# A change to a kernel

A Trainium2 kernel in Tile for eight cores. Each change is traced through the code before it is run; then its result is given, and at the end why.

## The inputs

From the reference program:

~~~python
kernel_name = 'mk_early_fusion_d1_tok_img1024_r4_447c3b'
~~~

The reference program's inputs, by name, type and shape, before any split over the cores:

~~~text
x: bfloat16 [16, 512, 256, 4]
txt: bfloat16 [16, 128, 256]
L0_tok_weight: bfloat16 [256, 4]
L0_tok_weighted_sum: bfloat16 [256, 256]
L0_attn_ln_g: bfloat16 [256]
L0_attn_ln_b: bfloat16 [256]
L0_attn_Wq: bfloat16 [256, 256]
L0_attn_bq: bfloat16 [256]
L0_attn_Wk: bfloat16 [256, 256]
L0_attn_bk: bfloat16 [256]
L0_attn_Wv: bfloat16 [256, 256]
L0_attn_bv: bfloat16 [256]
L0_attn_Wo: bfloat16 [256, 256]
L0_attn_bo: bfloat16 [256]
L0_ffn_router_w: bfloat16 [8, 256]
L0_ffn_w1: bfloat16 [8, 256, 1024]
L0_ffn_b1: bfloat16 [8, 1024]
L0_ffn_w2: bfloat16 [8, 1024, 256]
L0_ffn_b2: bfloat16 [8, 256]
~~~

## The kernel

This version passes the check below.

~~~python
import numpy as np
import concourse.bass as bass
import concourse.tile as tile
from concourse import mybir
from concourse.replica_groups import get_dma_mask_from_physical, logical_to_physical_core_id
AF = mybir.ActivationFunctionType
ALU = mybir.AluOpType
AX = mybir.AxisListType
F32 = mybir.dt.float32
BF = mybir.dt.bfloat16
F16 = mybir.dt.float16
I32 = mybir.dt.int32
U32 = mybir.dt.uint32
PSUM = bass.MemoryType.PSUM
DRAM = bass.MemoryType.DRAM
ENG = mybir.EngineType
NC = 8
NG = 3
TILES = ((("t", 0), ("t", 1), ("x", 0), ("x", 1)), (("x", 2), ("x", 3), ("x", 4), ("x", 5)), (("x", 6), ("x", 7)))
TT = tuple(len(t) for t in TILES)
TM = max(TT)
NF = 2
FT = (((0, 0), (0, 1), (0, 2), (0, 3), (1, 0), (1, 1)), ((1, 2), (1, 3), (2, 0), (2, 1)))
FN = tuple(len(t) for t in FT)
R = 256
E = 8
EPS = 1e-5
CAP = 1920.0
MAGIC = float(0x5F3759DF)
def input_shard_spec():
    ax = ("core_a", "core_b", "hbm")
    return {"x": (None, ax, None, None), "txt": (None, ax, None)}
def _consts():
    p = np.arange(128)
    t, b = p // 16, p % 16
    cols = {}
    cols["negid"] = -np.eye(128)
    cols["lstr"] = p[:, None] < p[None, :]
    cols["ones"] = np.ones((128, 128))
    cols["sb"] = b[:, None] == b[None, :]
    cols["st"] = (b[:, None] == b[None, :]) & (t[:, None] < t[None, :])
    cols["ind"] = b[:, None] == np.arange(16)[None, :]
    lb = np.zeros((128, 128))
    lb[0:16] = np.arange(16)[:, None] < b[None, :]
    bt = np.zeros((128, 128))
    bt[0:16] = np.arange(16)[:, None] == b[None, :]
    cols["lb"] = lb
    cols["bt"] = bt
    cols["hm"] = p[:, None] // 16 == np.arange(8)[None, :]
    names, off, parts = {}, 0, []
    for k, v in cols.items():
        names[k] = (off, v.shape[1])
        off += v.shape[1]
        parts.append(v.astype(np.float32))
    packed = np.concatenate(parts, 1).astype(np.float32)
    cm = np.zeros((8, 16, 8), np.float32)
    for c in range(8):
        cm[c] = (np.arange(8) < c)[None, :]
    return names, packed, cm.reshape(8, 128)
def kernel(tc, ins, outs):
    nc = tc.nc
    out = outs[0]
    names, packed, cmt = _consts()
    d_packed = nc.inline_tensor(packed.astype(np.float16), name="c_packed")
    d_ident = nc.inline_tensor(np.eye(128, dtype=np.float16), name="c_ident")
    d_cm = nc.inline_tensor(cmt, name="c_cm")
    from contextlib import ExitStack
    with ExitStack() as st:
        W = st.enter_context(tc.tile_pool(name="w", bufs=1))
        WE = st.enter_context(tc.tile_pool(name="we", bufs=1))
        A = st.enter_context(tc.tile_pool(name="a", bufs=1))
        L = st.enter_context(tc.tile_pool(name="l", bufs=2))
        PT = st.enter_context(tc.tile_pool(name="pt", bufs=2, space=PSUM))
        PM = st.enter_context(tc.tile_pool(name="pm", bufs=3, space=PSUM))
        FM = st.enter_context(tc.tile_pool(name="fm", bufs=3, space=PSUM))
        DR = st.enter_context(tc.tile_pool(name="dr", bufs=1, space=DRAM))
        nc.scalar.preload_act_table_set("exp_and_others")
        ident = W.tile([128, 128], F16, name="ident")
        nc.scalar.dma_start(ident[:], d_ident[:, :])
        identb = W.tile([128, 128], BF, name="identb")
        nc.vector.tensor_copy(identb[:], ident[:])
        x = ins["x"]
        txt = ins["txt"]
        xt = {}
        def load_tile(g, j, eng):
            a = j % 2
            kind, n = TILES[g][j - a]
            t0 = 8 * n
            if kind == "x":
                t = L.tile([128, 1024], BF, name="xin", bufs=8)
                eng.dma_start(t[:], x[:, t0:t0 + 16, :, :].rearrange("b (t a) i d -> a t b (i d)", a=2)[a])
            else:
                t = L.tile([128, 256], BF, name="junk")
                eng.dma_start(t[:], txt[:, t0:t0 + 16, :].rearrange("b (t a) d -> a t b d", a=2)[a])
            xt[g, j] = t
        wsum = W.tile([128, 2, 256], BF, name="wsum")
        wtk = W.tile([128, 2, 4], BF, name="wtk")
        nc.sync.dma_start(wsum[:], ins["L0_tok_weighted_sum"][:, :].rearrange("(k p) i -> p k i", p=128))
        nc.scalar.dma_start(wtk[:], ins["L0_tok_weight"][:, :].rearrange("(k p) d -> p k d", p=128))
        for j in (2, 3, 0, 1):
            load_tile(0, j, nc.sync if j % 2 == 0 else nc.scalar)
        QBs = [[W.tile([128, 8, 128 * TM], F16, name=f"QB{i}{m}") for m in range(2)] for i in range(2)]
        def zero(eng, t, n):
            for f in range(0, n, 2 * 2304):
                eng.memset(t[:, f:min(n, f + 2 * 2304)].bitcast(F32), 0.0)
        zero(nc.gpsimd, QBs[0][1][:].rearrange("p a b -> p (a b)"), 4096)
        cst = W.tile([128, packed.shape[1]], F16, name="cst")
        nc.gpsimd.dma_start(cst[:], d_packed[:, :])
        cn = {k: cst[:, o:o + n] for k, (o, n) in names.items()}
        vec = W.tile([16, 128], BF, name="vec")
        for i, nm in enumerate(["ln_g", "ln_b", "bq", "bk", "bv"]):
            nc.gpsimd.dma_start(vec[2 * i:2 * i + 2, :], ins["L0_attn_" + nm][:].rearrange("(k f) -> k f", k=2))
        wqkvo = {}
        for i, nm in enumerate("qkvo"):
            t = L.tile([128, 2, 256], BF, name="ys", bufs=4)
            (nc.scalar if i % 2 == 0 else nc.sync).dma_start(t[:], ins["L0_attn_W" + nm][:, :].rearrange("(k p) e -> p k e", p=128))
            wqkvo[nm] = t
        for g in (1, 2):
            for j in range(TT[g]):
                load_tile(g, j, nc.sync)
        rw = W.tile([8, 256], BF, name="rw")
        nc.gpsimd.dma_start(rw[:], ins["L0_ffn_router_w"][:, :])
        bo = W.tile([1, 256], BF, name="bo")
        nc.gpsimd.dma_start(bo[:], ins["L0_attn_bo"][:].rearrange("(a f) -> a f", a=1))
        KMs = [W.tile([128, 2, 2, 1152], F16, name=f"KM{i}") for i in range(2)]
        V1 = [W.tile([128, TT[g], 16, 17], F16, name=f"V1{g}") for g in range(NG)]
        zero(nc.vector, KMs[0][:].rearrange("p a b c -> p (a b c)"), 4608)
        for g in range(NG):
            nc.gpsimd.memset(V1[g][:, :, :, 16:17], 1.0)
        zero(nc.gpsimd, KMs[1][:].rearrange("p a b c -> p (a b c)"), 4608)
        zero(nc.gpsimd, QBs[1][1][:].rearrange("p a b -> p (a b)"), 4096)
        sel = W.tile([128, TM, 256], F16, name="sel")
        nc.gpsimd.tensor_copy(sel[:], ident[:, 1:1 + TM].unsqueeze(2).to_broadcast([128, TM, 256]))
        cTs = [W.tile([128, 128], F16, name=f"cT{g}") for g in range(NG)]
        for t in cTs:
            nc.gpsimd.memset(t[:], 0.0)
        b12 = W.tile([128, 1280], BF, name="b12")
        nc.gpsimd.memset(b12[:].bitcast(F32), 0.0)
        nc.gpsimd.dma_start(b12[0:8, 0:1024], ins["L0_ffn_b1"][:, :])
        nc.gpsimd.dma_start(b12[0:8, 1024:1280], ins["L0_ffn_b2"][:, :])
        pid = nc.sync.partition_id()
        cmask = W.tile([16, 8], F32, name="cmask")
        nc.sync.dma_start(cmask[:], d_cm[bass.ds(pid, 1), :].rearrange("a (p f) -> (a p) f", p=16))
        wex = {}
        def load_w(e, w, gate=None):
            w1v = w[:, 0:2048].rearrange("p (k f) -> p k f", k=2)
            w2v = w[:, 2048:4096].rearrange("p (c d) -> p c d", c=8)
            if gate is not None:
                nc.vector.tensor_copy(w[:, 2047:2049], gate)
            nc.sync.dma_start(w1v, ins["L0_ffn_w1"][e, :, :].rearrange("(k p) f -> p k f", p=128))
            nc.sync.dma_start(w2v, ins["L0_ffn_w2"][e, :, :].rearrange("(c p) d -> p c d", p=128))
            wex[e] = (w1v, w2v)
        for e in range(2):
            load_w(e, WE.tile([128, 4096], BF, name=f"wx{e}"))
        islot = W.tile([128, E * R // 2], F16, name="islot")
        nc.gpsimd.iota(islot[:], pattern=[[1, E * R // 2]], base=0, channel_multiplier=0, allow_small_or_imprecise_dtypes=True)
        rev = W.tile([128, 8], F32, name="rev")
        nc.gpsimd.iota(rev[:], pattern=[[-1, 8]], base=8, channel_multiplier=0, allow_small_or_imprecise_dtypes=True)
        yTs = [W.tile([128, 2, R], BF, name=f"yT{i}") for i in range(2)]
        for t in yTs:
            nc.gpsimd.memset(t[:], 0.0)
        hm = W.tile([128, 8], F32, name="hm")
        w2a = L.tile([128, 2, 256, 4], F16, name="hT")
        for k in range(2):
            nc.vector.tensor_tensor(
                w2a[:, k, :, :], wsum[:, k, :].unsqueeze(2).to_broadcast([128, 256, 4]),
                wtk[:, k, :].unsqueeze(1).to_broadcast([128, 256, 4]), ALU.mult)
        w2t = L.tile([128, 8, 256], F16, name="hT")
        for k in range(2):
            pt = FM.tile([128, 8, 128], F16, name="fm")
            for c in range(8):
                nc.tensor.transpose(pt[:, c, :], w2a[:, k, :, :].rearrange("p i d -> p (i d)")[:, 128 * c:128 * c + 128], ident[:])
            nc.scalar.copy(w2t[:, :, 128 * k:128 * k + 128], pt[:])
        bias = W.tile([128, 3, 2], F32, name="bias")
        bq4 = W.tile([128, 2], F32, name="bq4")
        woh = W.tile([128, 2, 256], F16, name="woh")
        rwT = W.tile([128, 2, 8], F16, name="rwT")
        wf = {}
        def prep():
            nc.vector.tensor_copy(hm[:], cn["hm"])
            pt = FM.tile([128, 16], BF, name="fm")
            nc.tensor.transpose(pt[:, 0:10], vec[0:10, :], identb[0:10, 0:10])
            vT = W.tile([128, 16], F32, name="vT")
            nc.vector.tensor_copy(vT[:, 0:10], pt[:, 0:10])
            vTb = W.tile([128, 16], BF, name="vTb")
            nc.vector.tensor_copy(vTb[:, 0:10], pt[:, 0:10])
            for nm in "qkv":
                t = W.tile([128, 2, 256], F16, name="wf" + nm)
                for k in range(2):
                    nc.vector.tensor_scalar(out=t[:, k, :], in0=wqkvo[nm][:, k, :], scalar1=vT[:, k:k + 1], scalar2=None, op0=ALU.mult)
                wf[nm] = t
            pb = FM.tile([128, 8], F32, name="fm")
            for ni, nm in enumerate("qkv"):
                for m in range(2):
                    for k in range(2):
                        nc.tensor.matmul(pb[:, 2 * ni + m:2 * ni + m + 1], lhsT=wqkvo[nm][:, k, 128 * m:128 * m + 128],
                                         rhs=vTb[:, 2 + k:3 + k], start=(k == 0), stop=(k == 1))
            nc.vector.tensor_tensor(bias[:].rearrange("p a b -> p (a b)"), pb[:, 0:6], vT[:, 4:10], ALU.add)
            nc.vector.tensor_scalar(out=bq4[:], in0=bias[:, 0, :], scalar1=0.25, scalar2=None, op0=ALU.mult)
            bvh = W.tile([128, 2], F16, name="bvh")
            nc.vector.tensor_copy(bvh[:], bias[:, 2, :])
            nc.vector.tensor_copy(woh[:], wqkvo["o"][:])
            yield
            pbo = FM.tile([1, 256], F32, name="fm")
            for m in range(2):
                nc.tensor.matmul(pbo[:], lhsT=bvh[:, m:m + 1], rhs=woh[:, m, :], start=(m == 0), stop=(m == 1))
            bof = W.tile([1, 256], F16, name="bof")
            nc.vector.tensor_tensor(bof[:], pbo[:], bo[:], ALU.add)
            nc.gpsimd.tensor_copy(sel[0:1, :, :], bof[:].unsqueeze(1).to_broadcast([1, TM, 256]))
            pt = FM.tile([128, 2, 8], BF, name="fm")
            for k in range(2):
                nc.tensor.transpose(pt[:, k, :], rw[:, 128 * k:128 * k + 128], identb[0:8, 0:8])
            nc.vector.tensor_copy(rwT[:], pt[:])
            yield
        lgj = W.tile([128, sum(FN), 8], F32, name="lgj")
        cpj = W.tile([128, sum(FN)], F32, name="cpj")
        cntl = W.tile([16, NF, 2, 8], F32, name="cntl")
        nc.gpsimd.memset(cntl[:], 0.0)
        yd = [DR.tile([E * R, 256], BF, name=f"yd{g}") for g in range(NF)]
        rb2 = W.tile([128, 4096], BF, name="rb2")
        rbuf = {}
        st_g = [dict() for _ in range(NG)]
        st_f = [dict() for _ in range(NF)]
        X3 = [A.tile([128, FN[f], 256], BF, name=f"x3b{f}") for f in range(NF)]
        PLG = [A.tile([128, FN[f], 8], F32, name=f"plg{f}") for f in range(NF)]
        def fkind(f, i):
            c, j = FT[f][i]
            return TILES[c][j]
        def rsqrt(eng, y, v, n):
            t = L.tile([128, n], F32, name=f"nt{n}")
            eng.tensor_scalar(out=y.bitcast(I32), in0=v.bitcast(I32), scalar1=-0.5, scalar2=MAGIC, op0=ALU.mult, op1=ALU.add)
            for _ in range(2):
                if eng is nc.vector:
                    eng.scalar_tensor_tensor(out=t[:], in0=y, scalar=-0.5, in1=y, op0=ALU.mult, op1=ALU.mult)
                    eng.tensor_tensor(t[:], t[:], v, ALU.mult)
                    eng.scalar_tensor_tensor(out=y, in0=t[:], scalar=1.5, in1=y, op0=ALU.add, op1=ALU.mult)
                else:
                    eng.tensor_tensor(t[:], y, y, ALU.mult)
                    eng.tensor_tensor(t[:], t[:], v, ALU.mult)
                    eng.tensor_scalar(out=t[:], in0=t[:], scalar1=-0.5, scalar2=1.5, op0=ALU.mult, op1=ALU.add)
                    eng.tensor_tensor(y, y, t[:], ALU.mult)
        def chain(g):
            S = st_g[g]
            T = TT[g]
            NP = T // 2
            N = 128 * T
            def mmt(shape, dt):
                return FM.tile(shape, dt, name="fm") if S.get("alt") else PM.tile(shape, dt, name="mm")
            def trt(shape, dt):
                return FM.tile(shape, dt, name="fm") if S.get("alt") else PT.tile(shape, dt, name="tr")
            h = A.tile([128, T, 256], F16, name=f"h{g}")
            stt = A.tile([128, T, 6], F32, name=f"st{g}")
            mv = A.tile([128, T, 2], F32, name=f"mv{g}")
            for j in range(T):
                if TILES[g][j][0] == "t":
                    nc.vector.tensor_copy(h[:, j, :], xt[g, j][:])
                    nc.vector.bn_stats(stt[:, j, :], xt[g, j][:])
                else:
                    pt = trt([128, 8, 128], BF)
                    for c in range(8):
                        nc.tensor.transpose(pt[:, c, :], xt[g, j][:, 128 * c:128 * c + 128], identb[:])
                    xT = L.tile([128, 8, 128], BF, name="xT")
                    if j % 2 == 0 and g == 0:
                        nc.vector.tensor_copy(xT[:], pt[:])
                    else:
                        nc.scalar.copy(xT[:], pt[:])
                    ph = mmt([128, 256], F32)
                    for c in range(8):
                        nc.tensor.matmul(ph[:], lhsT=xT[:, c, :], rhs=w2t[:, c, :], start=(c == 0), stop=(c == 7))
                    nc.vector.bn_stats(stt[:, j, :], ph[:])
                    nc.scalar.copy(h[:, j, :], ph[:])
                nc.vector.bn_aggr(mv[:, j, :], stt[:, j, :])
                yield "tok"
            ve = A.tile([128, 2, T], F32, name=f"ve{g}")
            eng = nc.vector if g == 0 else nc.gpsimd
            eng.tensor_scalar(out=ve[:, 1, :], in0=mv[:, :, 1], scalar1=1.0 + EPS, scalar2=EPS * EPS, op0=ALU.mult, op1=ALU.add)
            eng.tensor_scalar(out=ve[:, 0, :], in0=mv[:, :, 1], scalar1=EPS, scalar2=None, op0=ALU.add)
            rr = A.tile([128, 2, T], F32, name=f"rr{g}")
            rsqrt(eng, rr[:].rearrange("p a b -> p (a b)"), ve[:].rearrange("p a b -> p (a b)"), 2 * T)
            yield "ln1"
            zT = A.tile([128, 2, N], F16, name=f"zT{g % 2}")
            for pr_ in range(NP):
                z = L.tile([128, 2, 256], F16, name="z")
                for u in range(2):
                    i = 2 * pr_ + u
                    nc.vector.tensor_scalar(out=z[:, u, :], in0=h[:, i, :], scalar1=mv[:, i, 0:1], scalar2=rr[:, 1, i:i + 1], op0=ALU.subtract, op1=ALU.mult)
                pt = trt([128, 2, 256], F16)
                for u in range(2):
                    for k in range(2):
                        nc.tensor.transpose(pt[:, k, 128 * u:128 * u + 128], z[:, u, 128 * k:128 * k + 128], ident[:])
                if pr_ == 0:
                    nc.vector.tensor_copy(zT[:, :, 256 * pr_:256 * pr_ + 256], pt[:])
                else:
                    nc.scalar.copy(zT[:, :, 256 * pr_:256 * pr_ + 256], pt[:])
                yield "z"
            qT = A.tile([128, 2, N], F16, name=f"qT{g % 2}")
            QB = [QBs[g % 2][m][:, :, 0:N] for m in range(2)]
            S["QB"] = QB
            for m in (1, 0):
                for c0 in range(0, N, 512):
                    cw = min(512, N - c0)
                    pi = mmt([128, cw], F32)
                    for k in range(2):
                        nc.tensor.matmul(pi[:], lhsT=wf["q"][:, k, 128 * m:128 * m + 128], rhs=zT[:, k, c0:c0 + cw], start=(k == 0), stop=(k == 1))
                    nc.scalar.activation(qT[:, m, c0:c0 + cw], pi[:], AF.Identity, scale=0.25, bias=bq4[:, m:m + 1])
                for hh in range(8):
                    if m == 0 and g < 2:
                        nc.vector.tensor_scalar(out=QB[0][:, hh, :], in0=qT[:, m, :], scalar1=hm[:, hh:hh + 1], scalar2=None, op0=ALU.mult)
                    else:
                        nc.sync.dma_start(QB[m][16 * hh:16 * hh + 16, hh, :], qT[16 * hh:16 * hh + 16, m, :])
                yield "q"
            cc6 = L.tile([128, 8], F16, name="cc6")
            nc.gpsimd.memset(cc6[:], 1.0)
            nc.vector.scalar_tensor_tensor(out=cc6[:, 1:1 + T], in0=mv[:, :, 0], scalar=-1.0, in1=rr[:, 0, :], op0=ALU.mult, op1=ALU.mult)
            r1p = A.tile([128, T], F32, name=f"r1p{g}")
            nc.vector.tensor_scalar(out=r1p[:], in0=rr[:, 0, :], scalar1=1.0, scalar2=None, op0=ALU.add)
            sm2 = A.tile([128, 2, T], F32, name=f"sm2{g}")
            mn2 = A.tile([128, T], F32, name=f"mn2{g}")
            def keys(p_):
                KM = KMs[p_ % 2]
                for m in range(2):
                    pk = mmt([128, 256], F32)
                    for k in range(2):
                        nc.tensor.matmul(pk[:], lhsT=wf["k"][:, k, 128 * m:128 * m + 128], rhs=zT[:, k, 256 * p_:256 * p_ + 256], start=(k == 0), stop=(k == 1))
                    dg = KM[:, m, :, :].rearrange("p a (j c) -> p a j c", c=144)[:, :, :, 0:16]
                    src = pk[:].rearrange("p (a j b) -> p a j b", a=2, j=8)
                    nc.scalar.activation(dg, src, AF.Identity, bias=bias[:, 1, m:m + 1])
            def vals(p_):
                pv = mmt([128, 2, 256], F32)
                for u in range(2):
                    a = 2 * p_ + u
                    for k in range(2):
                        nc.tensor.matmul(pv[:, u, :], lhsT=zT[:, k, 128 * a:128 * a + 128], rhs=wf["v"][:, k, :], start=(k == 0), stop=(k == 1))
                nc.scalar.copy(V1[g][:, 2 * p_:2 * p_ + 2, :, 0:16], pv[:].rearrange("p u (h d) -> p u h d", h=16))
            keys(0)
            yield "k"
            r2 = A.tile([128, T], F32, name=f"r2{g}")
            def pair(p_):
                sl = slice(2 * p_, 2 * p_ + 2)
                KM = KMs[p_ % 2]
                ps = mmt([128, 2, 2, 128], F32)
                for u in range(2):
                    a = 2 * p_ + u
                    for m in range(2):
                        for j in range(8):
                            nc.tensor.matmul(ps[:, u, m, :].rearrange("p (h s) -> p h s", h=8), lhsT=KM[:, m, u, 128 * j:128 * j + 128],
                                             rhs=QB[m][:, :, 128 * a + 16 * j:128 * a + 16 * j + 16], start=(j == 0 and m == 0 and u == 0), stop=(j == 7), skip_group_check=True)
                sc = L.tile([128, 4, 128], F16, name="sc")
                nc.scalar.copy(sc[:], ps[:].rearrange("p u m c -> p (u m) c"))
                if p_ + 1 < NP:
                    keys(p_ + 1)
                yield "s1"
                pt = trt([128, 4, 128], F16)
                for um in range(4):
                    nc.tensor.transpose(pt[:, um, :], sc[:, um, :], ident[:])
                vals(p_)
                mx = L.tile([128, 4, 8], F16, name="mx")
                nc.vector.tensor_reduce(mx[:], pt[:].rearrange("p m (t q) -> p m t q", t=8), axis=AX.X, op=ALU.max)
                mxb = L.tile([128, 4, 8, 16], F16, name="mxb")
                nc.vector.tensor_copy(mxb[:], mx[:].unsqueeze(3).to_broadcast([128, 4, 8, 16]))
                yield "s2a"
                for um in range(4):
                    nc.tensor.matmul(ps[:, um // 2, um % 2, :], lhsT=mxb[:, um, :, :].rearrange("p t q -> p (t q)"), rhs=cn["negid"], start=False, stop=True, skip_group_check=True)
                Ex = L.tile([128, 2, 16, 16], F16, name="Ex")
                nc.scalar.activation(Ex[:], ps[:].rearrange("p u m (h s) -> p u (m h) s", h=8), AF.Exp)
                EB = L.tile([128, 2, 16, 128], F16, name="EB")
                for t in range(8):
                    if t < 6:
                        nc.vector.tensor_scalar(out=EB[:, :, :, 16 * t:16 * t + 16], in0=Ex[:], scalar1=hm[:, t:t + 1], scalar2=None, op0=ALU.mult)
                    else:
                        nc.scalar.activation(EB[:, :, :, 16 * t:16 * t + 16], Ex[:], AF.Copy, scale=hm[:, t:t + 1])
                if p_ == 0:
                    pt = trt([8, 128], F16)
                    nc.tensor.transpose(pt[:], cc6[:], ident[:])
                    nc.vector.tensor_copy(cTs[g][0:8, :], pt[:])
                yield "s2b"
                on = L.tile([128, 2, 16, 16], F16, name="on")
                for u in range(2):
                    a = 2 * p_ + u
                    po = mmt([128, 16, 17], F32)
                    for hh in range(16):
                        nc.tensor.matmul(po[:, hh, :], lhsT=EB[:, u, hh, :], rhs=V1[g][:, a, hh, :], start=True, stop=True)
                    rc = L.tile([128, 16], F32, name="rc")
                    nc.vector.reciprocal(rc[:], po[:, :, 16])
                    nc.vector.tensor_tensor(on[:, u], po[:, :, 0:16], rc[:].unsqueeze(2).to_broadcast([128, 16, 16]), ALU.mult)
                yield "o1"
                pt = trt([128, 2, 2, 128], F16)
                for u in range(2):
                    for m in range(2):
                        nc.tensor.transpose(pt[:, u, m, :], on[:, u].rearrange("p h d -> p (h d)")[:, 128 * m:128 * m + 128], ident[:])
                oT = L.tile([128, 2, 2, 128], F16, name="oT")
                nc.scalar.copy(oT[:], pt[:])
                yield "o2a"
                pw = mmt([128, 2, 256], F32)
                for u in range(2):
                    a = 2 * p_ + u
                    nc.tensor.matmul(pw[:, u, :], lhsT=cTs[g][:], rhs=sel[:, a, :], start=True, stop=False)
                    for m in range(2):
                        nc.tensor.matmul(pw[:, u, :], lhsT=oT[:, u, m, :], rhs=woh[:, m, :], start=False, stop=(m == 1))
                for u in range(2):
                    a = 2 * p_ + u
                    nc.vector.scalar_tensor_tensor(out=h[:, a, :], in0=h[:, a, :], scalar=r1p[:, a:a + 1], in1=pw[:, u, :], op0=ALU.mult, op1=ALU.add, accum_out=sm2[:, 0, a:a + 1])
                for u in range(2):
                    a = 2 * p_ + u
                    junk = L.tile([128, 256], BF, name="junk")
                    nc.scalar.activation(junk[:], h[:, a, :], AF.Square, accum_out=sm2[:, 1, a:a + 1])
                yield "o2b"
                ve2 = L.tile([128, 2], F32, name="ve2")
                eng = nc.gpsimd if g == 0 else nc.vector
                eng.tensor_scalar(out=mn2[:, sl], in0=sm2[:, 0, sl], scalar1=1.0 / 256, scalar2=None, op0=ALU.mult)
                eng.tensor_scalar(out=ve2[:], in0=sm2[:, 1, sl], scalar1=1.0 / 256, scalar2=EPS, op0=ALU.mult, op1=ALU.add)
                msq = L.tile([128, 2], F32, name="msq")
                eng.tensor_tensor(msq[:], mn2[:, sl], mn2[:, sl], ALU.mult)
                eng.tensor_tensor(ve2[:], ve2[:], msq[:], ALU.subtract)
                rsqrt(eng, r2[:, sl], ve2[:], 2)
                yield "x0"
                x3 = L.tile([128, 2, 256], F16, name="x3")
                for u in range(2):
                    i = 2 * p_ + u
                    nc.vector.tensor_scalar(out=x3[:, u, :], in0=h[:, i, :], scalar1=mn2[:, i:i + 1], scalar2=r2[:, i:i + 1], op0=ALU.subtract, op1=ALU.mult)
                f, i0 = next((f, FT[f].index((g, 2 * p_))) for f in range(NF) if (g, 2 * p_) in FT[f])
                nc.gpsimd.tensor_copy(X3[f][:, i0:i0 + 2, :], x3[:])
                yield "x1a"
                pt = trt([128, 2, 2, 128], F16)
                for u in range(2):
                    for k in range(2):
                        nc.tensor.transpose(pt[:, u, k, :], x3[:, u, 128 * k:128 * k + 128], ident[:])
                x3T = L.tile([128, 2, 2, 128], F16, name="x3T")
                nc.scalar.copy(x3T[:], pt[:])
                yield "x1b"
                pl = mmt([128, 2, 8], F32)
                for u in range(2):
                    for k in range(2):
                        nc.tensor.matmul(pl[:, u, :], lhsT=x3T[:, u, k, :], rhs=rwT[:, k, :], start=(k == 0), stop=(k == 1))
                nc.vector.tensor_copy(PLG[f][:, i0:i0 + 2, :], pl[:])
                yield "x1c"
            S["pair"] = pair
            S["h"] = h
            yield "ready"
        def route(g):
            S = st_f[g]
            T = FN[g]
            plg = PLG[g]
            def mmt(shape, dt):
                return PM.tile(shape, dt, name="mm")
            revb = rev[:].unsqueeze(1).to_broadcast([128, T, 8])
            mxl = L.tile([128, T], F32, name=f"mxl{g}")
            nc.vector.tensor_reduce(mxl[:], plg[:], axis=AX.X, op=ALU.max)
            mxlb = mxl[:].unsqueeze(2).to_broadcast([128, T, 8])
            oh = L.tile([128, T, 8], F32, name=f"oh0{g}")
            nc.vector.tensor_tensor(oh[:], plg[:], mxlb, ALU.is_equal)
            nc.vector.tensor_tensor(oh[:], oh[:], revb, ALU.mult)
            am = L.tile([128, T], F32, name=f"am{g}")
            nc.vector.tensor_reduce(am[:], oh[:], axis=AX.X, op=ALU.max)
            ohb = A.tile([128, T, 8], F16, name=f"ohb{g}")
            nc.vector.tensor_tensor(ohb[:], revb, am[:].unsqueeze(2).to_broadcast([128, T, 8]), ALU.is_equal)
            lg = lgj[:, sum(FN[:g]):sum(FN[:g + 1]), :]
            nc.vector.tensor_tensor(lg, plg[:], mxlb, ALU.subtract)
            pr = mmt([128, T + 1, 8], F32)
            nc.tensor.matmul(pr[:, 0:T, :], lhsT=cn["lstr"], rhs=ohb[:], start=True, stop=False, skip_group_check=True)
            for sh in range(1, T + 1):
                nc.tensor.matmul(pr[:, sh:T + 1, :], lhsT=cn["ones"], rhs=ohb[:, 0:T + 1 - sh, :], start=False, stop=(sh == T), skip_group_check=True)
            ne = A.tile([128, 8], I32, name=f"ne{g}")
            nc.vector.tensor_scalar(out=ne[:], in0=pr[:, T, :], scalar1=1.0, scalar2=float(R), op0=ALU.max, op1=ALU.min)
            es = L.tile([128, T], F32, name=f"es{g}")
            nc.vector.tensor_scalar(out=es[:], in0=am[:], scalar1=-float(R), scalar2=8.0 * R, op0=ALU.mult, op1=ALU.add)
            rk8 = L.tile([128, T, 8], F32, name=f"rk8{g}")
            rk = L.tile([128, T], F32, name=f"rk{g}")
            nc.vector.tensor_tensor(rk8[:], pr[:, 0:T, :], ohb[:], ALU.mult)
            nc.vector.tensor_reduce(rk[:], rk8[:], axis=AX.X, op=ALU.add)
            sid2 = A.tile([128, 2, T], F32, name=f"sid2{g}")
            nc.vector.tensor_scalar(out=sid2[:, 0, :], in0=rk[:], scalar1=float(R) - 0.5, scalar2=8192.0, op0=ALU.is_ge, op1=ALU.mult)
            nc.vector.tensor_tensor(rk[:], es[:], rk[:], ALU.add)
            nc.vector.tensor_tensor(sid2[:, 0, :], sid2[:, 0, :], rk[:], ALU.add)
            nc.vector.tensor_scalar(out=sid2[:, 1, :], in0=sid2[:, 0, :], scalar1=-4.0 * R, scalar2=None, op0=ALU.add)
            sidu = A.tile([128, T], U32, name=f"sidu{g}")
            nc.vector.tensor_copy(sidu[:], sid2[:, 0, :])
            S["ne"], S["sid2"], S["sidu"], S["ohb"], S["lg"] = ne, sid2, sidu, ohb, lg
            pc = mmt([16, 2, 8], F32)
            for sg, kind in enumerate("xt"):
                js = [j for j in range(T) if fkind(g, j)[0] == kind]
                for j in js:
                    nc.tensor.matmul(pc[:, sg, :], lhsT=cn["ind"], rhs=ohb[:, j, :], start=(j == js[0]), stop=(j == js[-1]))
                if js:
                    nc.vector.tensor_copy(cntl[:, g, sg, :], pc[:, sg, :])
        def chosen(g0, g1):
            t0, t1 = sum(FN[:g0]), sum(FN[:g1])
            lg = lgj[:, t0:t1, :]
            nc.scalar.activation(lg, lg, AF.Tanh, scale=0.5)
            dn = L.tile([128, t1 - t0, 8], F32, name=f"dn{t0}")
            nc.vector.tensor_scalar(out=dn[:], in0=lg, scalar1=-1.0, scalar2=1.0, op0=ALU.mult, op1=ALU.add)
            nc.vector.reciprocal(dn[:], dn[:])
            nc.vector.scalar_tensor_tensor(out=lg, in0=lg, scalar=1.0, in1=dn[:], op0=ALU.add, op1=ALU.mult)
            cp = cpj[:, t0:t1]
            nc.vector.tensor_reduce(cp, lg, axis=AX.X, op=ALU.add)
            nc.vector.reciprocal(cp, cp)
            for g in range(g0, g1):
                st_f[g]["cp"] = cpj[:, sum(FN[:g]):sum(FN[:g + 1])]
        wide = []
        def ffn(g, order):
            S = st_f[g]
            T = FN[g]
            ne = S["ne"]
            x3 = X3[g]
            Pc = {}
            def build_p(hf):
                for i in range(T):
                    P = L.tile([128, 4, R], BF, name="xin", bufs=8)
                    nc.vector.tensor_scalar(out=P[:].rearrange("p e r -> p (e r)"), in0=islot[:], scalar1=S["sid2"][:, hf, i:i + 1], scalar2=None, op0=ALU.is_equal)
                    Pc[hf, i] = P
            def dispatch(n):
                e = order[n]
                if n == 2:
                    build_p(1)
                rv = nc.tensor.value_load(ne[0:1, e:e + 1])
                sr = nc.tensor.shape_register(e)
                nc.tensor.move_shape([sr], [[(1, rv)]])
                ra = nc.scalar.value_load(ne[0:1, e:e + 1])
                sa = nc.scalar.shape_register(e)
                nc.scalar.move_shape([sa], [[(1, ra), (R, 2)]])
                sb = nc.tensor.shape_register(8 + e)
                nc.tensor.move_shape([sb], [[(0, rv)]])
                px = FM.tile([128, 2, R], F32, name="fm") if not wide else PM.tile([128, 2, R], F32, name="mm")
                for k in range(2):
                    for i in range(T):
                        nc.tensor.matmul(px[:, k, :].shape_from_register(sr), lhsT=x3[:, i, 128 * k:128 * k + 128],
                                         rhs=Pc[e // 4, i][:, e % 4, :].shape_from_register(sr), start=(i == 0), stop=(i == T - 1))
                xs = L.tile([128, 2, R], BF, name="xs")
                nc.scalar.activation(xs[:].shape_from_register(sa), px[:].shape_from_register(sa), AF.Copy)
                return e, xs, sr, sb, sa
            def flush(e, yT):
                pt = FM.tile([128, 2, 256], BF, name="fm") if not wide else PT.tile([128, 2, 256], BF, name="tr")
                for s in range(2):
                    for k in range(2):
                        nc.tensor.transpose(pt[:, s, 128 * k:128 * k + 128], yT[:, k, 128 * s:128 * s + 128], identb[:])
                ys = L.tile([128, 2, 256], BF, name="ys", bufs=4)
                nc.scalar.copy(ys[:], pt[:])
                nc.sync.dma_start(yd[g][R * e:R * e + R, :].rearrange("(s p) d -> p s d", p=128), ys[:])
            def mm1(e, xs, sr, sb, sa, hT, h4):
                w1t = wex[e][0]
                for q in (2 * h4, 2 * h4 + 1):
                    ph = FM.tile([128, 2, R], F32, name="fm")
                    for cc in range(2):
                        c = 2 * q + cc
                        o = ph[:, cc, :].shape_from_register(sr)
                        nc.tensor.matmul(o, lhsT=b12[:, 128 * c:128 * c + 128], rhs=identb[:, e:e + 1].to_broadcast([128, R]).shape_from_register(sb), start=True, stop=False)
                        for k in range(2):
                            nc.tensor.matmul(o, lhsT=w1t[:, k, 128 * c:128 * c + 128], rhs=xs[:, k, :].shape_from_register(sr), start=False, stop=(k == 1))
                    nc.scalar.activation(hT[:, 2 * q:2 * q + 2, :].shape_from_register(sa), ph[:].shape_from_register(sa), AF.Gelu)
            def mm2(n, e, sr, sb, sa, hT):
                w2e = wex[e][1]
                py = FM.tile([128, 2, R], F32, name="fm") if not wide else PM.tile([128, 2, R], F32, name="mm")
                for k in range(2):
                    o = py[:, k, :].shape_from_register(sr)
                    nc.tensor.matmul(o, lhsT=b12[:, 1024 + 128 * k:1152 + 128 * k], rhs=identb[:, e:e + 1].to_broadcast([128, R]).shape_from_register(sb), start=True, stop=False)
                    for c in range(8):
                        nc.tensor.matmul(o, lhsT=w2e[:, c, 128 * k:128 * k + 128], rhs=hT[:, c, :].shape_from_register(sr), start=False, stop=(c == 7))
                yT = yTs[n % 2]
                nc.scalar.activation(yT[:].shape_from_register(sa), py[:].shape_from_register(sa), AF.Copy)
                return (e, yT)
            build_p(0)
            yield
            cur = dispatch(0)
            yield
            prev = None
            for n in range(8):
                e, xs, sr, sb, sa = cur
                hT = L.tile([128, 8, R], BF, name="hT")
                mm1(e, xs, sr, sb, sa, hT, 0)
                if prev is not None:
                    pend = mm2(*prev)
                mm1(e, xs, sr, sb, sa, hT, 1)
                yield
                if n < 7:
                    cur = dispatch(n + 1)
                if prev is not None:
                    flush(*pend)
                prev = (n, e, sr, sb, sa, hT)
                yield
            flush(*mm2(*prev))
            yg = A.tile([128, T, 256], BF, name=f"x3b{g}")
            for i in range(T):
                nc.gpsimd.indirect_dma_start(out=yg[:, i, :], out_offset=None, in_=yd[g][:, :],
                                             in_offset=bass.IndirectOffsetOnAxis(ap=S["sidu"][:, i:i + 1], axis=0))
            S["yg"] = yg
        cnta = W.tile([16, NC, 16 * NF], F32, name="cnta")
        allb = W.tile([128, 8], F16, name="allb")
        nc.gpsimd.memset(allb[:], 0.0)
        base = W.tile([128, NF, 2, 8], F16, name="base")
        nc.gpsimd.memset(base[:], 0.0)
        def exchange():
            with tc.collective(replica_groups=[list(range(8))], shared_outs=[cnta[:]], sems=1) as cc:
                (rv,) = cc.sems
                inc = cc.remote_dma_broadcast_einops(cnta[:], cntl[:].rearrange("p a b e -> p (a b e)"), remote_sem=rv, repeat="R p f -> S p R f")
                cc.wait_inc(rv, inc, acquire=[cnta[:]])
            tot = W.tile([16, 2, 8, NC], F32, name="tot")
            v = cnta[:].rearrange("p c (g s e) -> p g s e c", g=NF, s=2)
            nc.vector.tensor_tensor(tot[:], v[:, 0], v[:, 1], ALU.add)
            for g in range(2, NF):
                nc.vector.tensor_tensor(tot[:], tot[:], v[:, g], ALU.add)
            sm = W.tile([16, 2, 8], F32, name="sm")
            nc.vector.tensor_reduce(sm[:], tot[:], axis=AX.X, op=ALU.add)
            nc.vector.tensor_tensor(allb[0:16, :], sm[:, 0, :], sm[:, 1, :], ALU.add)
            nc.vector.tensor_tensor(tot[:].rearrange("p s e c -> p (s e) c"), tot[:].rearrange("p s e c -> p (s e) c"),
                                    cmask[:].unsqueeze(1).to_broadcast([16, 16, 8]), ALU.mult)
            pre = W.tile([16, 2, 8], F32, name="pre")
            nc.vector.tensor_reduce(pre[:], tot[:], axis=AX.X, op=ALU.add)
            nc.vector.tensor_tensor(pre[:, 1, :], pre[:, 1, :], sm[:, 0, :], ALU.add)
            nc.vector.tensor_copy(base[0:16, 0, :, :], pre[:])
            for g in range(1, NF):
                nc.vector.tensor_tensor(base[0:16, g, :, :], base[0:16, g - 1, :, :], cntl[:, g - 1, :, :], ALU.add)
            for g in range(NF):
                S = st_f[g]
                T = FN[g]
                ohb = S["ohb"]
                pq = PM.tile([128, T, 8], F32, name="mm")
                nc.tensor.matmul(pq[:], lhsT=cn["st"], rhs=ohb[:], start=True, stop=False, skip_group_check=True)
                for kind in "xt":
                    js = [j for j in range(T) if fkind(g, j)[0] == kind]
                    if js:
                        for i0 in js[::2]:
                            nc.tensor.matmul(pq[:, i0, :], lhsT=cn["st"], rhs=ohb[:, i0 + 1, :], start=False, stop=False, skip_group_check=True)
                            nc.tensor.matmul(pq[:, i0 + 1, :], lhsT=cn["st"], rhs=ohb[:, i0, :], start=False, stop=False, skip_group_check=True)
                            nc.tensor.matmul(pq[:, i0 + 1, :], lhsT=ident[:], rhs=ohb[:, i0, :], start=False, stop=False, skip_group_check=True)
                            for i2 in range(js[0], i0):
                                for i in (i0, i0 + 1):
                                    nc.tensor.matmul(pq[:, i, :], lhsT=cn["sb"], rhs=ohb[:, i2, :], start=False, stop=False, skip_group_check=True)
                for i in range(T):
                    sg = 0 if fkind(g, i)[0] == "x" else 1
                    nc.tensor.matmul(pq[:, i, :], lhsT=cn["lb"], rhs=allb[:], start=False, stop=False, skip_group_check=True)
                    nc.tensor.matmul(pq[:, i, :], lhsT=cn["bt"], rhs=base[:, g, sg, :], start=False, stop=True, skip_group_check=True)
                q8 = L.tile([128, T, 8], F32, name=f"q8{g}")
                nc.vector.tensor_tensor(q8[:], pq[:], ohb[:], ALU.mult)
                gt = A.tile([128, T], F32, name=f"gt{g}")
                nc.vector.tensor_reduce(gt[:], q8[:], axis=AX.X, op=ALU.add)
                nc.vector.tensor_scalar(out=gt[:], in0=gt[:], scalar1=CAP - 0.5, scalar2=None, op0=ALU.is_lt)
                S["gt"] = gt
        def combine(g):
            S = st_f[g]
            nc.vector.tensor_tensor(S["gt"][:], S["gt"][:], S["cp"], ALU.mult)
            for i in range(FN[g]):
                nc.vector.scalar_tensor_tensor(out=S["yg"][:, i, :], in0=S["yg"][:, i, :], scalar=S["gt"][:, i:i + 1], in1=st_g[FT[g][i][0]]["h"][:, FT[g][i][1], :], op0=ALU.mult, op1=ALU.add)
        def send(cc, g):
            fin = st_f[g]["yg"]
            rv = cc.sems[sum(FN[:g]) // 2:sum(FN[:g + 1]) // 2]
            for arm in tc.SwitchCoreId([ENG.Pool], n=128):
                r = arm.logical % 8
                dst = logical_to_physical_core_id(arm.logical - r)
                mask = get_dma_mask_from_physical(arm.pa.phys, dst)
                pa = type(arm.pa).from_phys(dst, node_id=arm.node_id_4)
                for p_ in range(FN[g] // 2):
                    cc.remote_dma(rbuf[g][p_][:, r, :, :], fin[:, 2 * p_:2 * p_ + 2, :], remote_sem=rv[p_],
                                  pid=pa.pnc, routing_id=pa.rid, dma_engine_mask=mask)
                if r == 0:
                    n = 0
                    for q in range(8):
                        src = logical_to_physical_core_id(arm.logical + q)
                        n += bin(get_dma_mask_from_physical(src, arm.pa.phys)).count("1")
                    for p_ in range(FN[g] // 2):
                        cc.wait_inc(rv[p_], n, acquire=[rbuf[g][p_]])
        def store(g, engs, ps):
            qs = [{ENG.SP: nc.sync, ENG.Activation: nc.scalar, ENG.Pool: nc.gpsimd}[e] for e in engs]
            for arm in tc.SwitchCoreId(engs, n=128):
                if arm.logical % 8 == 0:
                    for p_ in ps:
                        kind, n0 = fkind(g, 2 * p_)
                        for r in range(8):
                            p0 = 64 * r + 8 * n0 if kind == "x" else 512 + 16 * r + 8 * n0
                            eng = qs[r % len(engs)]
                            eng.dma_start(out[:, p0:p0 + 16, :].rearrange("b (t a) d -> t b (a d)", a=2), rbuf[g][p_][:, r, :, :].rearrange("p a d -> p (a d)"))
        def go(it, n=99):
            for _ in range(n):
                if next(it, StopIteration) is StopIteration:
                    return
        def until(it, *tags):
            while True:
                t = next(it, None)
                if t is None or t in tags:
                    return
        ch = [chain(g) for g in range(NG)]
        pp_ = prep()
        for g in range(1, NG):
            st_g[g]["alt"] = True
        go(ch[0], 4)
        go(pp_, 1)
        go(ch[0], 1)
        go(ch[0], 2)
        go(ch[1], 1)
        go(ch[0], 2)
        go(pp_)
        go(ch[0], 2)
        go(ch[1], 3)
        hooks = {0: [(1, 3)], 1: [(1, 2), (2, 1)], 2: [(1, 2), (2, 2)], 3: [(2, 2)], 4: [(2, 1)], 5: [(2, 2)]}
        starts = [0, 1, 3, 4, 6]
        pairs = [(0, 0), (0, 1), (1, 0), (1, 1), (2, 0)]
        live = {}
        first = 13
        fr = None
        for rd in range(0, 16):
            if rd == 1:
                for e in range(2, 4):
                    load_w(e, WE.tile([128, 4096], BF, name=f"wx{e}"), st_g[0]["QB"][1][:, 0, 0:2])
            if rd == first:
                for g in range(1, NG):
                    st_g[g]["alt"] = False
                chosen(0, 1)
                fr = ffn(0, [0, 1, 2, 3, 4, 5, 6, 7])
                go(fr, 1)
            for i, (g, p) in enumerate(pairs):
                k = rd - starts[i]
                if k == 0:
                    live[i] = st_g[g]["pair"](p)
                if 0 <= k < 10:
                    go(live[i], 1)
                if k == 9 and i in (2, 4):
                    route(0 if i == 2 else 1)
            for (g, n) in hooks.get(rd, ()):
                go(ch[g], n)
            if fr is not None:
                go(fr, 2)
            if rd in (5, 7):
                for m in range(2):
                    load_w(4 + m + rd - 5, QBs[1 if rd == 5 else 0][m][:].rearrange("p a b -> p (a b)").bitcast(BF))
        wide.append(1)
        exchange()
        f1 = ffn(1, [0, 1, 2, 3, 4, 5, 6, 7])
        go(fr, 15)
        go(f1, 1)
        go(fr)
        v4 = lambda t: t.rearrange("p (r a d) -> p r a d", r=8, a=2)
        bufs = [v4(KMs[i][:].rearrange("p a b c -> p (a b c)")[:, 0:4096].bitcast(BF)) for i in range(2)]
        bufs += [v4(L.tile([128, 4096], BF, name="EB")[:]) for i in range(2)] + [v4(rb2[:])]
        rbuf[0], rbuf[1] = bufs[0:3], bufs[3:5]
        with tc.collective(replica_groups=[list(range(8))], shared_outs=bufs, sems=sum(FN) // 2) as cc:
            with tc.manual_schedule(engines={ENG.SP, ENG.DVE}):
                go(f1, 5)
                chosen(1, 2)
                go(f1, 2)
                combine(0)
                send(cc, 0)
                store(0, [ENG.Pool], [0])
                go(f1)
                store(0, [ENG.SP], [1, 2])
                combine(1)
                send(cc, 1)
                store(1, [ENG.SP, ENG.Activation, ENG.Pool], [0, 1])
~~~

## The check

Each version is built for the chip and then run in the instruction-level simulator with its race detector on. The run must end, and the outputs must be finite and agree with the reference within bounds. A version can fail by a data race, a semaphore race, a deadlock, NaN or inf, wrong values, a read of memory that it has not written, or a refusal by the build. The simulator fills memory that was never written with NaN and refuses most reads of bytes that still belong to an earlier tile. Tile gives a tile its slot at its first write; tiles of one tag take their slots in the order in which the code first writes them, while other ready work may be reordered; a deadlock over slots is found when the kernel is built.

## Change 1, to the kernel above

~~~diff
--- before.py
+++ after.py
@@ -23,6 +23,7 @@
 FT = (((0, 0), (0, 1), (0, 2), (0, 3), (1, 0), (1, 1)), ((1, 2), (1, 3), (2, 0), (2, 1)))
 FN = tuple(len(t) for t in FT)
 R = 256
+RC = R
 E = 8
 EPS = 1e-5
 CAP = 1920.0
@@ -156,6 +157,8 @@
         nc.gpsimd.iota(islot[:], pattern=[[1, E * R // 2]], base=0, channel_multiplier=0, allow_small_or_imprecise_dtypes=True)
         rev = W.tile([128, 8], F32, name="rev")
         nc.gpsimd.iota(rev[:], pattern=[[-1, 8]], base=8, channel_multiplier=0, allow_small_or_imprecise_dtypes=True)
+        spill = W.tile([128, max(FN)], F32, name="spill")
+        nc.gpsimd.iota(spill[:], pattern=[[128, max(FN)]], base=E * R, channel_multiplier=1, allow_small_or_imprecise_dtypes=True)
         yTs = [W.tile([128, 2, R], BF, name=f"yT{i}") for i in range(2)]
         for t in yTs:
             nc.gpsimd.memset(t[:], 0.0)
@@ -216,7 +219,7 @@
         cpj = W.tile([128, sum(FN)], F32, name="cpj")
         cntl = W.tile([16, NF, 2, 8], F32, name="cntl")
         nc.gpsimd.memset(cntl[:], 0.0)
-        yd = [DR.tile([E * R, 256], BF, name=f"yd{g}") for g in range(NF)]
+        yd = [DR.tile([E * R + 128 * FN[g], 256], BF, name=f"yd{g}") for g in range(NF)]
         rb2 = W.tile([128, 4096], BF, name="rb2")
         rbuf = {}
         st_g = [dict() for _ in range(NG)]
@@ -460,8 +463,11 @@
             nc.tensor.matmul(pr[:, 0:T, :], lhsT=cn["lstr"], rhs=ohb[:], start=True, stop=False, skip_group_check=True)
             for sh in range(1, T + 1):
                 nc.tensor.matmul(pr[:, sh:T + 1, :], lhsT=cn["ones"], rhs=ohb[:, 0:T + 1 - sh, :], start=False, stop=(sh == T), skip_group_check=True)
-            ne = A.tile([128, 8], I32, name=f"ne{g}")
-            nc.vector.tensor_scalar(out=ne[:], in0=pr[:, T, :], scalar1=1.0, scalar2=float(R), op0=ALU.max, op1=ALU.min)
+            ne = A.tile([128, 9], I32, name=f"ne{g}")
+            nc.vector.tensor_scalar(out=ne[:, 0:8], in0=pr[:, T, :], scalar1=1.0, scalar2=float(RC), op0=ALU.max, op1=ALU.min)
+            nm = L.tile([128, 1], F32, name=f"nm{g}")
+            nc.vector.tensor_reduce(nm[:], pr[:, T, :], axis=AX.X, op=ALU.max)
+            nc.vector.tensor_copy(ne[:, 8:9], nm[:])
             es = L.tile([128, T], F32, name=f"es{g}")
             nc.vector.tensor_scalar(out=es[:], in0=am[:], scalar1=-float(R), scalar2=8.0 * R, op0=ALU.mult, op1=ALU.add)
             rk8 = L.tile([128, T, 8], F32, name=f"rk8{g}")
@@ -469,9 +475,13 @@
             nc.vector.tensor_tensor(rk8[:], pr[:, 0:T, :], ohb[:], ALU.mult)
             nc.vector.tensor_reduce(rk[:], rk8[:], axis=AX.X, op=ALU.add)
             sid2 = A.tile([128, 2, T], F32, name=f"sid2{g}")
-            nc.vector.tensor_scalar(out=sid2[:, 0, :], in0=rk[:], scalar1=float(R) - 0.5, scalar2=8192.0, op0=ALU.is_ge, op1=ALU.mult)
+            ovf = L.tile([128, T], F32, name=f"ovf{g}")
+            spl = L.tile([128, T], F32, name=f"spl{g}")
+            nc.vector.tensor_scalar(out=ovf[:], in0=rk[:], scalar1=float(RC) - 0.5, scalar2=None, op0=ALU.is_ge)
             nc.vector.tensor_tensor(rk[:], es[:], rk[:], ALU.add)
-            nc.vector.tensor_tensor(sid2[:, 0, :], sid2[:, 0, :], rk[:], ALU.add)
+            nc.vector.tensor_tensor(spl[:], spill[:, 0:T], rk[:], ALU.subtract)
+            nc.vector.tensor_tensor(spl[:], spl[:], ovf[:], ALU.mult)
+            nc.vector.tensor_tensor(sid2[:, 0, :], rk[:], spl[:], ALU.add)
             nc.vector.tensor_scalar(out=sid2[:, 1, :], in0=sid2[:, 0, :], scalar1=-4.0 * R, scalar2=None, op0=ALU.add)
             sidu = A.tile([128, T], U32, name=f"sidu{g}")
             nc.vector.tensor_copy(sidu[:], sid2[:, 0, :])
@@ -578,11 +588,43 @@
                 prev = (n, e, sr, sb, sa, hT)
                 yield
             flush(*mm2(*prev))
+            yield "pre"
             yg = A.tile([128, T, 256], BF, name=f"x3b{g}")
             for i in range(T):
                 nc.gpsimd.indirect_dma_start(out=yg[:, i, :], out_offset=None, in_=yd[g][:, :],
                                              in_offset=bass.IndirectOffsetOnAxis(ap=S["sidu"][:, i:i + 1], axis=0))
             S["yg"] = yg
+        def dense(g):
+            S = st_f[g]
+            ne, x3 = S["ne"], X3[g]
+            rv = nc.values_load(ne[0:1, 8:9])
+            with tc.If(rv > RC):
+                for i in range(FN[g]):
+                    oh = L.tile([128, 8], F32, name="ohd")
+                    nc.vector.tensor_copy(oh[:], S["ohb"][:, i, :])
+                    pt = PM.tile([128, 2, 128], BF, name="mm")
+                    for k in range(2):
+                        nc.tensor.transpose(pt[:, k, :], x3[:, i, 128 * k:128 * k + 128], identb[:])
+                    xd = L.tile([128, 2, R], BF, name="x3T")
+                    nc.scalar.copy(xd[:, :, 0:128], pt[:])
+                    acc = L.tile([128, 2, 256], BF, name="oT")
+                    nc.vector.memset(acc[:], 0.0)
+                    for e in range(8):
+                        w1t, w2e = wex[e]
+                        ob = identb[:, e:e + 1].to_broadcast([128, 128])
+                        hd = L.tile([128, 8, 128], BF, name="xT")
+                        for c in range(8):
+                            ph = PM.tile([128, 128], F32, name="mm")
+                            nc.tensor.matmul(ph[:], lhsT=b12[:, 128 * c:128 * c + 128], rhs=ob, start=True, stop=False)
+                            for k in range(2):
+                                nc.tensor.matmul(ph[:], lhsT=w1t[:, k, 128 * c:128 * c + 128], rhs=xd[:, k, 0:128], start=False, stop=(k == 1))
+                            nc.scalar.activation(hd[:, c, 0:128], ph[:], AF.Gelu)
+                        py = PM.tile([128, 256], F32, name="mm")
+                        nc.tensor.matmul(py[:], lhsT=ob, rhs=b12[:, 1024:1280], start=True, stop=False)
+                        for c in range(8):
+                            nc.tensor.matmul(py[:], lhsT=hd[:, c, 0:128], rhs=w2e[:, c, :], start=False, stop=(c == 7))
+                        nc.vector.scalar_tensor_tensor(out=acc[:, 0, :], in0=py[:], scalar=oh[:, e:e + 1], in1=acc[:, 0, :], op0=ALU.mult, op1=ALU.add)
+                    nc.sync.dma_start(yd[g][E * R + 128 * i:E * R + 128 * i + 128, :], acc[:, 0, :])
         cnta = W.tile([16, NC, 16 * NF], F32, name="cnta")
         allb = W.tile([128, 8], F16, name="allb")
         nc.gpsimd.memset(allb[:], 0.0)
@@ -724,8 +766,9 @@
         wide.append(1)
         exchange()
         f1 = ffn(1, [0, 1, 2, 3, 4, 5, 6, 7])
-        go(fr, 15)
+        until(fr, "pre")
         go(f1, 1)
+        dense(0)
         go(fr)
         v4 = lambda t: t.rearrange("p (r a d) -> p r a d", r=8, a=2)
         bufs = [v4(KMs[i][:].rearrange("p a b c -> p (a b c)")[:, 0:4096].bitcast(BF)) for i in range(2)]
@@ -739,6 +782,8 @@
                 combine(0)
                 send(cc, 0)
                 store(0, [ENG.Pool], [0])
+                until(f1, "pre")
+                dense(1)
                 go(f1)
                 store(0, [ENG.SP], [1, 2])
                 combine(1)
~~~

### Trace

1. Hunks in order.
- `RC = R`, so 256.
- `spill`: a [128, 6] F32 tile in pool W, written by a Pool iota.
- `yd[g]` grows from 2048 to 2048 + 128*FN[g] rows: 2816 and 2560.
- `ne` becomes [128, 9] I32. Column 8 takes the maximum count, through the new L tile `nm`.
- `sid2[:, 0, :]` is rebuilt from `ovf`, `spl` and `spill`.
- `ffn` gains `yield "pre"` before the gather.
- `dense(g)` is new. It has a `values_load` and a `tc.If`, and uses tags ohd, mm, x3T, oT and xT. It stores to the spill rows of `yd`.
- `go(fr, 15)` becomes `until(fr, "pre")`, with `dense(0)` between `go(f1, 1)` and `go(fr)`.
- `until(f1, "pre")` and `dense(1)` are added inside the manual schedule.

2. Index arithmetic. The iota gives 2048 + 128*i + p. For T = 6 the last is 2048 + 640 + 127 = 2815, inside 2816 rows. For T = 4 the last is 2559, inside 2560. With `ovf` = 0, `spl` is 0 and `sid2` is es + rank, as before. With `ovf` = 1, rk + (spill - rk) is the spill row, exact in F32. Could a spilled token match a column of `islot`? Half 0 compares at least 2048 with 0..1023. Half 1 compares at least 1024 with 0..1023. Neither matches.

3. `ne`. Columns 0..7 are clamped to 1..256 and column 8 is the unclamped maximum. `tensor_reduce` reads `pr[:, T, :]`, one PSUM input on VectorE, which is legal. The dispatch loads still use `ne[0:1, e:e + 1]` with e at most 7. Every byte read has a writer.

4. Unwritten rows. If the branch is not taken, the spill rows of `yd` stay unwritten. The gather reads only the rows named in `sidu`. A spill row is named only when rank >= 256, which needs a count above 256, and that is the condition `rv > RC`. Reads and writes agree.

5. Operands in `dense`. `pt` is BF from BF `x3` with `identb`. `py` is 256 F32, or 1 KiB, inside a bank. `lhsT=ob` is column e of the identity repeated 128 times, so the product with `b12[:, 1024:1280]` is row e in every partition. xd, acc and hd need 1024, 1024 and 2048 bytes per partition, equal to the existing x3T, oT and xT sizes. The select by `oh[:, e:e+1]` adds one expert and seven zeros. The store goes to rows 2048 + 128*i. `wex` holds all eight keys by round 7, so the lookups resolve.

6. Where does `until(fr, "pre")` stop? Its code is `t = next(it, None)` and then `if t is None or t in tags: return`. The other yields of `ffn` are bare `yield`, whose value is None. The first bare yield therefore ends `until`. It advances `fr` one step and not to "pre".

7. Position of `fr`. Round 13 does `go(fr, 1)`, then rounds 13, 14 and 15 do `go(fr, 2)` each, 7 yields in all. Yield 1 follows `build_p(0)` and yield 2 follows `dispatch(0)`. Yields 3 and 4 belong to n = 0, 5 and 6 to n = 1, and 7 and 8 to n = 2. The old `go(fr, 15)` ran through yield 18, then the gather, to the end. Now `until` stops at yield 8: `dispatch(3)` has been issued and dispatches 4 to 7 have not. The gather is still in the later `go(fr)`, after all flushes, so its data is not early.

8. Tag xin, bufs = 8. `fr` has T = 6. `build_p(0)` makes tiles 0..5 and `build_p(1)`, at n = 2, makes 6..11. Tiles 6 and 7 take the two free slots. Tiles 8..11 take the slots of 0..3 once `dispatch(3)` has read them. Dispatches 4 to 7 read tiles 6..11 through `Pc[e // 4, i]`, so those are free only after `dispatch(7)`.

9. `go(f1, 1)` now comes next and runs `build_p(0)` for T = 4, tiles 12..15. Tiles 12 and 13 take the slots of 4 and 5, whose last reader is `dispatch(3)`. Tiles 14 and 15 need the slots of 6 and 7. Those last readers are in the `dispatch(7)` that `go(fr)` issues after `dense(0)`. In the passing order all of `fr` came before `go(f1, 1)`, so this inversion did not exist.

10. Does the inversion alone block? Without a boundary other ready work may be reordered: the writes of 14 and 15 could be delayed until `dispatch(7)` is scheduled. Between them, however, stands `with tc.If(rv > RC)`. Its contents are scheduled as one discrete unit and do not interleave with instructions outside. If everything printed before it is closed off first, the DVE write of tile 14 must be placed before the branch. It waits for the release of tile 6, that release waits for matmuls after the branch, and those cannot be placed until the earlier part is done. That is a cycle over slots, whatever the data.

11. Could the unit float instead? Its inputs are `ne`, `X3[0]`, `ohb` and weights, none from xin. With `wide` set, `dispatch(4)` takes `px` from tag mm, whose first write follows the mm tiles inside the branch. So `dispatch(4)` must come after the unit. If the unit may pass the blocked write of tile 14, the schedule completes. The printed lines do not show the builder's treatment of pending work at a branch, so the cycle is likely and not certain.

12. `dense(1)`. `f1` stands at 1 + 5 + 2 = 8 yields, and `until` again moves one, to 9. That is after `mm1` and `mm2` of n = 3. Its xin tiles are 4 + 4 = 8 and all are already held, with the earlier readers issued. hT has n = 2 and n = 3 in its two slots. Nothing waits across this branch. `pend` lies in `yTs`, a fixed tile that the branch does not touch. Shape registers set for e = 3 are not rewritten in the branch.

13. Cross-core order. `send(cc, 0)` and the Pool wait on the receiving core precede `dense(1)`. The peers' sends for g = 0 also precede their `dense(1)`, so as traced the g = 0 arrivals do not wait for a peer's `dense(1)`.

14. `yg` reuses tag `x3b{g}` with bufs = 1. Its first write is in the gather, after every dispatch and after `dense`, both readers of `X3[g]`. That order is sound.

15. Weighing. Arithmetic, spill rows and operands close. The firm finding is that `until` stops at a None yield, leaving `dense(0)` and the four tiles of `f1` ahead of dispatches 4 to 7. With eight xin slots and a branch between, tiles 14 and 15 wait for readers beyond the branch. The forecast is a slot deadlock found at the build. If the branch may move ahead of the blocked writes, the version should pass; the riskiest new access would then be the gather from the enlarged `yd`, closed by `scalar1=float(RC) - 0.5` agreeing with `rv > RC`.

Verdict before the run: it deadlocks (chance of passing: 36 in 100).

### Result

The version passed the check.

## Why change 1 passed

A near version deadlocked:

~~~text
concourse.bass_interp.DeadlockException: Deadlock detected!
Tile fm_5134 (needed by I-5135, InstMatmult from kernel.py::556) is waiting for a slot of tag 'fm' (without tag= or offset=, a tile's tag is its name) of pool 'fm' (bufs=3); all of that tag's slots are held by fm_5110, fm_5118, fm_5126.
Tile x3b0_2484 (needed by I-2487, InstDMACopy from kernel.py::594) is waiting for a slot of tag 'x3b0' (without tag= or offset=, a tile's tag is its name) of pool 'a' (bufs=1); all of that tag's slots are held by x3b0_250.
If the tiles on a line above must be live at the same time, raise bufs= for their tag or give some of them another tag.
[cut]
~~~

From that version to this one:

~~~diff
--- before.py
+++ after.py
@@ -589,5 +589,5 @@
                 yield
             flush(*mm2(*prev))
-            yield
+            yield "pre"
             yg = A.tile([128, T, 256], BF, name=f"x3b{g}")
             for i in range(T):
@@ -606,12 +606,12 @@
                     for k in range(2):
                         nc.tensor.transpose(pt[:, k, :], x3[:, i, 128 * k:128 * k + 128], identb[:])
-                    xd = L.tile([128, 2, R], BF, name="xs")
+                    xd = L.tile([128, 2, R], BF, name="x3T")
                     nc.scalar.copy(xd[:, :, 0:128], pt[:])
-                    acc = L.tile([128, 2, 256], BF, name="ys", bufs=4)
+                    acc = L.tile([128, 2, 256], BF, name="oT")
                     nc.vector.memset(acc[:], 0.0)
                     for e in range(8):
                         w1t, w2e = wex[e]
                         ob = identb[:, e:e + 1].to_broadcast([128, 128])
-                        hd = L.tile([128, 8, R], BF, name="hT")
+                        hd = L.tile([128, 8, 128], BF, name="xT")
                         for c in range(8):
                             ph = PM.tile([128, 128], F32, name="mm")
@@ -767,7 +767,6 @@
         exchange()
         f1 = ffn(1, [0, 1, 2, 3, 4, 5, 6, 7])
-        go(fr, 15)
+        until(fr, "pre")
         go(f1, 1)
-        go(fr, 1)
         dense(0)
         go(fr)
@@ -784,5 +783,5 @@
                 send(cc, 0)
                 store(0, [ENG.Pool], [0])
-                go(f1, 9)
+                until(f1, "pre")
                 dense(1)
                 go(f1)
~~~

The easiest place to break is the second tile of tag `x3b{g}`, with one slot. `yg` takes it at the gather, while `dense` still reads `X3[g]`; the gather must follow `dense`.

In the near version `fr` stands at 7 yields and has 19 in all, so `go(fr, 15)` exhausts it, gather included, before `dense(0)`. The message shows this: x3b0_2484, needed by an InstDMACopy, waits for the slot of x3b0_250, whose later reader is `dense(0)`. `dense(0)` cannot go first there, because it stores to the `yd[0]` that the gather traced before it reads. The blocked `fm` tile is likely a consequence.

Here `until(fr, "pre")` returns at the next bare `yield` (None), yield 8, not at "pre". The gather therefore remains in the `go(fr)` after `dense(0)`, and the spill rows are stored before it reads them.

That early stop leaves an `hT` tile live, which `mm2` reads after the branch. The tags `x3T`, `oT` and `xT` keep `dense` off the pipeline's `xs`, `ys` and `hT` slots. Whether keeping `hT` with this stop would deadlock was not run; one of its two slots is free at that point.

The rule is from the message and the check's text: a slot is taken at first write, after the old tile's last reader; other ready work may be reordered. The branch likely went ahead of the blocked `xin` writes.

On a chip. No chip run of this version is shown, and a pass in the simulator leaves that open.

The trace in hindsight. Steps 11 and 15 weighed wrongly. Step 10 derived its cycle only under the condition that everything printed before the branch "is closed off first", and that condition does not follow from "scheduled as one discrete unit"; Step 11 still called the cycle likely. A unit forbids interleaving; by itself it does not close off everything printed before it. The check's text lets other ready work be reordered, and Step 11 had listed why `dense(0)` is ready: it reads no `xin` tile, so it and then dispatches 4 to 7 can run while tile 14 waits. Step 15 still ranked the cycle first.

Step 14 was right and closed the real risk, but Step 15 named other lines as the closing ones. Steps 6 to 9 count correctly.

Step 12 misnames one call: at yield 9 `f1` has run `mm1` of n = 3 and `mm2` of n = 2. Its "Nothing waits across this branch" is also loose, since the `hT` of n = 3 is read afterwards; separate tags make that harmless. Step 13 speaks of a Pool wait, but `cc.wait_inc` as written executes nothing; it orders later accesses of the acquired buffers.

To carry over. When a reader of a tile is added beside a generator that later reuses its one-slot tag, count the yields to see that the reader comes before the reuse. A branch traced between a blocked write and its release is not by itself a deadlock; ask whether the branch depends, directly or through other work, on that write.
